# A change to a kernel

A Trainium2 kernel in Tile for eight cores. Each change is traced through the code before it is run; then its result is given, and at the end why.

## The inputs

From the reference program:

~~~python
kernel_name = 'mk_prb_d2_jaxref_r8_e7b4b1'
~~~

The reference program's inputs, by name, type and shape, before any split over the cores:

~~~text
L0_attn_x: bfloat16 [4, 1024, 128]
L0_attn_ln1_w: bfloat16 [128]
L0_attn_ln1_b: bfloat16 [128]
L0_attn_Wqk: bfloat16 [32, 128]
L0_attn_bqk: bfloat16 [32]
L0_attn_Wv: bfloat16 [256, 128]
L0_attn_bv: bfloat16 [256]
L0_attn_Wg: bfloat16 [256, 128]
L0_attn_bg: bfloat16 [256]
L0_attn_Wo: bfloat16 [128, 256]
L0_attn_bo: bfloat16 [128]
L0_attn_ln2_w: bfloat16 [128]
L0_attn_ln2_b: bfloat16 [128]
L0_attn_gamma: bfloat16 [4, 32]
L0_attn_beta: bfloat16 [4, 32]
L0_attn_pos_emb: bfloat16 [65]
L0_ffn_centroids: bfloat16 [64, 128]
L0_ffn_expert_biases: bfloat16 [64]
L0_ffn_Ws_up: bfloat16 [128, 64]
L0_ffn_Ws_down: bfloat16 [64, 128]
L0_ffn_W_up: bfloat16 [64, 128, 64]
L0_ffn_W_down: bfloat16 [64, 64, 128]
L1_attn_Wv: bfloat16 [128, 128]
L1_attn_bv: bfloat16 [128]
L1_attn_Wo: bfloat16 [128, 128]
L1_attn_bo: bfloat16 [128]
L1_ffn_gate_w: bfloat16 [8, 128]
L1_ffn_gate_b: bfloat16 [8]
L1_ffn_w0: bfloat16 [8, 256, 128]
L1_ffn_b0: bfloat16 [8, 256]
L1_ffn_w1: bfloat16 [8, 256, 128]
L1_ffn_b1: bfloat16 [8, 256]
L1_ffn_w2: bfloat16 [8, 128, 256]
L1_ffn_b2: bfloat16 [8, 128]
~~~

## The kernel

This version passes the check below. Parts that the changes do not touch are left out, as marked.

~~~python
from contextlib import ExitStack
import numpy as np
import ml_dtypes
from concourse import mybir, bass
from concourse.libnrt import PhysicalAddress, get_dma_mask_from_physical, logical_to_physical_core_id
BF = mybir.dt.bfloat16
HF = mybir.dt.float16
F32 = mybir.dt.float32
ACT = mybir.ActivationFunctionType
ALU = mybir.AluOpType
AX = mybir.AxisListType
EPS = 1e-5
# ... lines 13 to 26 left out
def _consts():
    c = np.zeros((128, 128 * 3 + 127), np.float32)
    c[:, 0:128] = np.eye(128)
    for m in range(128):
        h, d = divmod(m, 32)
# ... lines 32 to 55 left out
def kernel(tc, ins, outs):
    nc = tc.nc
    V, S, T, P = nc.vector, nc.scalar, nc.tensor, nc.gpsimd
    sp = nc.sync
# ... lines 60 to 62 left out
    H2 = range(2)
    EN = mybir.EngineType
    with tc.sbuf_pool(name="per", bufs=1) as per, tc.psum_pool(name="ps", bufs=2) as ps, ExitStack() as stp, ExitStack() as st0, ExitStack() as st1, ExitStack() as st2:
        l0 = st0.enter_context(tc.sbuf_pool(name="l0", bufs=1))
        pools = {"wk": l0, "sb": l0, "px": stp.enter_context(tc.psum_pool(name="px0", bufs=2))}
        def big(name, shape=(128, 2, 512), dt=F32):
            return pools["px"].tile(list(shape), dt, name=name, tag="big", bufs=2)
        def unit(name, shape=(128, 512), dt=F32):
            return pools["px"].tile(list(shape), dt, name=name, tag="unit", bufs=2)
        def tq32(name):
            return pools["px"].tile([128, 512], F32, name=name, tag="tq", bufs=2)
        def tp32(name):
            return ps.tile([128, 512], F32, name=name, tag="tp", bufs=2)
        def tpbf(name, shape, dt=BF):
            return ps.tile(shape, dt, name=name, tag="tp", bufs=2)
        def acc(name, shape=(128, 512)):
            return ps.tile(list(shape), F32, name=name, tag="acc", bufs=2)
        def keep(name, shape, dt=BF, bufs=1):
            return per.tile(list(shape), dt, name=name, bufs=bufs)
        def sb(name, shape, dt=BF):
            return pools["sb"].tile(list(shape), dt, name=name)
        def wkt(shape, dt, name, bufs=2):
            return pools["wk"].tile(list(shape), dt, name=name, bufs=bufs)
# ... lines 86 to 89 left out
        kvr = keep("kvr", [64, 256], HF)
        xall = keep("xall", [128, 2, 512])
        wup = sb("wup", [128, 64, 64])
# ... lines 93 to 97 left out
        sp.dma_start(out=x_sb[:].rearrange("p (s u) d -> p s u d", s=2), in_=ins["L0_attn_x"][0, :, :].rearrange("(s p u) d -> p s u d", s=2, u=2))
        cent = sb("cent", [64, 128])
        S.dma_start(out=cent[:], in_=ins["L0_ffn_centroids"][:, :])
        wupm = sb("wupm", [128, 8, 64])
        sp.dma_start(out=wupm[:], in_=ins["L0_ffn_W_up"][:, :, :].rearrange("e d f -> d e f"))
        eb = sb("eb", [128, 64])
        S.dma_start(out=eb[:], in_=ins["L0_ffn_expert_biases"][:].unsqueeze(0).to_broadcast([128, 64]))
        S.preload_act_table_set("silu_and_others")
        cst = keep("cst", [128, 128 * 3 + 127])
        sp.dma_start(out=cst[:], in_=cst_d[:, :])
        ident, perm, bsel = cst[:, 0:128], cst[:, 128:256], cst[:, 256:384]
        vrow = sb("vrow", [7, 128])
        S.dma_start(out=vrow[0:1, :], in_=ins["L0_attn_ln1_w"][:].unsqueeze(0))
        S.dma_start(out=vrow[1:2, :], in_=ins["L0_attn_ln1_b"][:].unsqueeze(0))
        S.dma_start(out=vrow[2:3, :], in_=ins["L0_attn_gamma"][:, :].rearrange("h d -> (h d)").unsqueeze(0))
        S.dma_start(out=vrow[3:4, :], in_=ins["L0_attn_beta"][:, :].rearrange("h d -> (h d)").unsqueeze(0))
        S.dma_start(out=vrow[4:6, :], in_=ins["L0_attn_bg"][:].rearrange("(c p) -> c p", c=2))
        S.dma_start(out=vrow[6:7, :].rearrange("p (a b) -> p a b", a=4), in_=ins["L0_attn_bqk"][:].unsqueeze(0).unsqueeze(1).to_broadcast([1, 4, 32]))
        wdnm = sb("wdnm", [128, 4, 128])
        wqkn = sb("wqkn", [32, 128])
        sp.dma_start(out=wqkn[:], in_=ins["L0_attn_Wqk"][:, :])
        wvn = sb("wvn", [128, 2, 128])
        sp.dma_start(out=wvn[:], in_=ins["L0_attn_Wv"][:, :].rearrange("(c p) d -> p c d", c=2))
        wgn = sb("wgn", [128, 2, 128])
        sp.dma_start(out=wgn[:], in_=ins["L0_attn_Wg"][:, :].rearrange("(c p) d -> p c d", c=2))
        pe_col = sb("pe_col", [33, 1])
        sp.dma_start(out=pe_col[:], in_=ins["L0_attn_pos_emb"][0:33].unsqueeze(1))
        rows = keep("rows", [128, 736])
        P.memset(rows[:].bitcast(mybir.dt.uint32), 0)
        sp.dma_start(out=rows[0:1, 32:288], in_=ins["L0_attn_bv"][:].unsqueeze(0))
        sp.dma_start(out=wdnm[:], in_=ins["L0_ffn_W_down"][:, :, :].rearrange("e f d -> (e f) d").rearrange("(k p) d -> p k d", p=128))
        rope = sb("rope", [128, 2, 512], HF)
        pid = sp.partition_id()
        sp.dma_start(out=rope[:], in_=rope_d[bass.ds((pid % 2) * 128, 128), :].rearrange("p (a n) -> p a n", a=2))
        wsu = sb("wsu", [128, 64])
        sp.dma_start(out=wsu[:], in_=ins["L0_ffn_Ws_up"][:, :])
        wsd = sb("wsd", [64, 128])
        sp.dma_start(out=wsd[:], in_=ins["L0_ffn_Ws_down"][:, :])
        won = sb("won", [128, 256])
        sp.dma_start(out=won[:], in_=ins["L0_attn_Wo"][:, :])
        sp.dma_start(out=rows[0:1, 608:736], in_=ins["L0_attn_ln2_b"][:].unsqueeze(0))
        wn = sb("wn", [128, 6, 128])
        ln2w = sb("ln2w", [128, 128])
        ld = {}
        sp.dma_start(out=wn[:, 2:4, :], in_=ins["L1_ffn_w1"][0, :, :].rearrange("(c p) d -> p c d", c=2))
        sp.dma_start(out=wn[:, 0:2, :], in_=ins["L1_ffn_w0"][0, :, :].rearrange("(c p) d -> p c d", c=2))
        sp.dma_start(out=wn[:, 4:6, :], in_=ins["L1_ffn_w2"][0, :, :].rearrange("d (c p) -> d c p", c=2))
        sp.dma_start(out=ln2w[:], in_=ins["L0_attn_ln2_w"][:].unsqueeze(0).to_broadcast([128, 128]))
        sp.dma_start(out=rows[0:1, 288:416], in_=ins["L0_attn_bo"][:].unsqueeze(0))
        def late_loads():
            ld["gb1"] = keep("gb1", [128, 8])
            sp.dma_start(out=ld["gb1"][:], in_=ins["L1_ffn_gate_b"][:].unsqueeze(0).to_broadcast([128, 8]))
            ld["gwn"] = sb("gwn", [8, 128])
            sp.dma_start(out=ld["gwn"][:], in_=ins["L1_ffn_gate_w"][:, :])
            ld["b01n"] = sb("b01n", [32, 128])
            sp.dma_start(out=ld["b01n"][0:16, :], in_=ins["L1_ffn_b0"][:, :].rearrange("e (c p) -> (e c) p", c=2))
            sp.dma_start(out=ld["b01n"][16:32, :], in_=ins["L1_ffn_b1"][:, :].rearrange("e (c p) -> (e c) p", c=2))
            ld["wv1n"] = sb("wv1n", [64, 128])
            sp.dma_start(out=ld["wv1n"][:], in_=ins["L1_attn_Wv"][:, :])
            ld["b2n"] = keep("b2n", [8, 128])
            sp.dma_start(out=ld["b2n"][:], in_=ins["L1_ffn_b2"][:, :])
            ld["bvb"] = keep("bvb", [128, 64])
            sp.dma_start(out=ld["bvb"][:], in_=ins["L1_attn_bv"][:].unsqueeze(0).to_broadcast([128, 64]))
            sp.dma_start(out=rows[0:1, 416:480], in_=ins["L1_attn_bv"][:].unsqueeze(0))
            sp.dma_start(out=rows[0:1, 480:608], in_=ins["L1_attn_bo"][:].unsqueeze(0))
            ld["wo1n"] = keep("wo1n", [128, 128])
            sp.dma_start(out=ld["wo1n"][:], in_=ins["L1_attn_Wo"][:, :])
# ... lines 165 to 167 left out
        P.memset(evw[:, 1024:2048], 0)
        mhalf = keep("mhalf", [128, 8], F32)
        P.memset(mhalf[:], -0.5)
        ones = keep("ones", [128, 512])
        P.memset(ones[:], 1.0)
        btab = sb("btab", [128, 128])
        P.memset(btab[:], -1e30)
        kvx = sb("kvx", [64, 256], HF)
        P.memset(kvx[:], 0.0)
        cc = st2.enter_context(tc.collective(replica_groups=GROUP, shared_outs=[kvr[:], xall[:], ev[:], wup[:], wdn[:]] + [w[:] for w in wl1], sems=8))
# ... lines 178 to 185 left out
        def spread(dst, src, sem):
            return cc.remote_dma_broadcast_einops(dst, src, remote_sem=cc.sems[sem], repeat="R p f -> S p R f")
        def transp(dst, src):
            T.transpose(dst, src, (idh[:] if src.dtype == HF else ident)[0:src.shape[0], 0:src.shape[0]])
        def ln_stats(src3, name, n=4):
            st = keep("st_" + name, [128, n, 6], F32)
            mv = keep("mv_" + name, [128, n, 2], F32)
            for t in range(n):
                V.bn_stats(st[:, t, :], src3[:, t, :])
            for t in range(n):
                V.bn_aggr(mv[:, t, :], st[:, t, :])
            return mv
        def rstd_of(mv, name, n=4):
            ve = keep("ve_" + name, [128, n], F32)
            V.tensor_scalar(ve[:], mv[:, :, 1], 1.0, EPS, ALU.mult, ALU.add)
            rs = keep("rs_" + name, [128, n], F32)
            P.tensor_tensor(rs[:], ve[:], mhalf[:, 0:n], ALU.pow)
            return rs
        mv0 = ln_stats(x_sb, "l0", 4)
        rs0 = rstd_of(mv0, "l0", n=4)
        ve0b = sb("ve0b", [128, 4], F32)
        V.tensor_scalar(ve0b[:], mv0[:, :, 1], 1.0 + EPS, EPS * EPS, ALU.mult, ALU.add)
        rs0b = sb("rs0b", [128, 4], F32)
        P.tensor_tensor(rs0b[:], ve0b[:], mhalf[:, 0:4], ALU.pow)
        n_up = spread(wup[:].rearrange("p (r e) f -> p r (e f)", r=8), wupm[:].rearrange("p e f -> p (e f)"), 3)
        idf = keep("idf", [128, 128], F32)
        V.tensor_copy(idf[:], ident)
        idh = keep("idh", [128, 128], HF)
        V.tensor_copy(idh[:], ident)
        def warm(n):
            dm = unit("dm")
            for _ in range(n):
                T.matmul(dm[:], warmt[:, 0:128], warmt[:], start=True, stop=True)
        pw = tpbf("pw0", [128, 8, 128])
        warm(7)
        transp(pw[:, 0, 0:64], cent[:])
# ... lines 222 to 229 stand in the diff
        pts = [acc("pt_xn0"), acc("pt_xn1")]
        for t in range(4):
            V.tensor_scalar(xn32[:, t, :], x_sb[:, t, :], mv0[:, t, 0:1], rs0[:, t:t + 1], ALU.subtract, ALU.mult)
            T.transpose(pts[t // 2][:, 128 * (t % 2):128 * (t % 2) + 128], xn32[:, t, :], idf[:])
# ... lines 234 to 239 stand in the diff
            if t == 1:
                cc.wait_inc(cc.sems[3], n_up, acquire=[wup[:]])
        n_dn = spread(wdn[:].rearrange("p (r e) f -> p r (e f)", r=8), wdnm[:].rearrange("p e f -> p (e f)"), 4)
        warm(3)
# ... lines 244 to 288 stand in the diff
            for j in range(4):
# ... lines 290 to 296 stand in the diff
        msk, wsel, wsum, wrec = r2([128, 2, 64], F32, "msk"), r2([128, 2, 64], F32, "wsel"), r2([128, 2], F32, "wsum"), r2([128, 2], F32, "wrec")
        cw, cwT = r2([128, 2, 64], HF, "cw"), r2([128, 256], HF, "cwT")
        for h in H2:
            P.memset(cwT[h][64:128, :], 0.0)
        vcol = sb("vcol", [128, 7], F32)
        wqkT = sb("wqkT", [128, 4, 32])
        x1T = sb("x1T", [128, 512], HF)
        wvgT = sb("wvgT", [128, 4, 128])
        wvT, wgT = wvgT[:, 0:2, :], wvgT[:, 2:4, :]
        vr = sb("vr", [1, 127])
        toe = nc.dram_tensor("toe", [64, 127], BF)
        toe_view = toe[:, :].rearrange("a b -> (a b)")[63:63 + 64 * 126].rearrange("(i j) -> i j", j=126)[:, 0:64]
# ... lines 309 to 316 stand in the diff
        pw1 = tpbf("pw1", [128, 6, 128])
        transp(pw1[:, 5, 0:7], vrow[:])
        transp(pw1[:, 4, 0:32], wqkn[:])
        for c in H2:
# ... lines 321 to 333 stand in the diff
        for t in H2:
            for h in H2:
                V.match_replace(repl[h][:, t, :], top8[h][:, t, :], biased[h][:, t, :], -3.0e38)
        for h in H2:
            V.tensor_tensor(msk[h][:], repl[h][:], biased[h][:], ALU.not_equal)
        for h in H2:
            V.scalar_tensor_tensor(wsel[h][:], th[h][:], 1.0, msk[h][:], ALU.add, ALU.mult)
        for h in H2:
            V.reduce_sum(wsum[h][:], wsel[h][:], AX.X)
        for h in H2:
            V.tensor_scalar(wsum[h][:], wsum[h][:], 2e-8, None, ALU.add)
        for h in H2:
# ... lines 346 to 364 stand in the diff
            cwb[h, q] = wkt([128, 16, 256], HF, "cwb", bufs=3)
            for a in H2:
                src = cw_d[h][:, :].rearrange("(k a) n -> a k n", a=2)[a:a + 1, 16 * q:16 * q + 16, :].to_broadcast([64, 16, 256])
                sp.dma_start(out=cwb[h, q][64 * a:64 * a + 64, :, :], in_=src)
        cw_load(0, 1)
        for a in H2:
            sp.dma_start(out=btab[64 * a:64 * a + 64, 64 * a:64 * a + 64], in_=toe_view)
        cw_load(1, 0)
        cw_load(1, 1)
        late_loads()
        b2n, bvb, gb1 = ld["b2n"], ld["bvb"], ld["gb1"]
        hh = sb("hh", [128, 512], HF)
        vtok = sb("vtok", [128, 4, 256], HF)
        r1 = sb("r1", [128, 512], HF)
        r2_ = sb("r2_", [128, 512], HF)
# ... lines 380 to 392 stand in the diff
            T.matmul(phs[:], perm, hh[:], start=True, stop=True)
            P.tensor_tensor(r1[:], hh[:], rope[:, 0, :], ALU.mult)
            st["phs"] = phs
        def g_rope():
# ... lines 397 to 407 stand in the diff
            for b in range(4):
                T.matmul(psq[:, 128 * b:128 * b + 128], rb[0:32, 128 * b:128 * b + 128], ra[0:32, 128 * b:128 * b + 128], start=False, stop=True, skip_group_check=True)
# ... lines 410 to 428 stand in the diff
            for c in H2:
                transp(pw[:, c, :], won[:, 128 * c:128 * c + 128])
            woT = sb("woT", [128, 2, 128])
            S.copy(woT[:], pw[:])
            st["woT"] = woT
        kvs = sb("kvs", [64, 256], HF)
        og = sb("og", [128, 2, 512], HF)
        def g_out(c):
            if c == 0:
# ... lines 438 to 444 stand in the diff
        def g_proj():
            woT = st["woT"]
            pyt = tp32("py")
            py = pyt[:].rearrange("p (t d) -> p t d", t=4)
            for t in range(4):
                for c in range(2):
                    T.matmul(py[:, t, :], og[:, c, 256 * (t // 2):256 * (t // 2) + 256].rearrange("e (p u) -> e u p", u=2)[:, t % 2, :], woT[:, c, :], start=(c == 0), stop=False)
                T.matmul(py[:, t, :], ones[:, 0:128], rows[:, 288:416], start=False, stop=True)
            mvy = ln_stats(py, "y")
            st["rsy"] = rstd_of(mvy, "y")
            for t in range(4):
                V.scalar_tensor_tensor(ylw[:, t, :], py[:, t, :], mvy[:, t, 0:1], ln2w[:], ALU.subtract, ALU.mult)
        x1 = keep("x1", [128, 4, 128], F32)
        xb32 = keep("xb32", [128, 4, 128], F32)
        xbT = keep("xbT", [128, 512])
        xbT32 = keep("xbT32", [128, 512], F32)
        gbc = [keep("gbc%d" % h, [128, 8, 256]) for h in H2]
        wgT8 = keep("wgT8", [8, 512])
        wg_d = [nc.dram_tensor("wg_d%d" % h, [8, 256], BF) for h in H2]
        bcol = keep("bcol", [128, 32], F32)
        gwT = keep("gwT", [128, 8], F32)
        wvT1 = keep("wvT1", [128, 64])
        wvp = keep("wvp", [128, 8, 32])
        bvp = keep("bvp", [1, 8, 32])
        bvc = keep("bvc", [128, 2], F32)
        wop = keep("wop", [128, 16, 4, 32])
        woT1 = keep("woT1", [128, 16, 128])
        vaug = keep("vaug", [128, 8, 8, 32])
        wm = [sb("wm%d" % k, [128, 2, 128]) for k in range(3)]
        n_w = {}
        def w_prep(k):
            pw = tpbf("pwl", [128, 2, 128])
            for j in H2:
                transp(pw[:, j, :], wn[:, 2 * k + j, :])
            S.copy(wm[k][:], pw[:])
            n_w[k] = spread(wl1[k][:].rearrange("p e j h -> p e (j h)"), wm[k][:].rearrange("p j h -> p (j h)"), 5 + k)
        def w_wait(k):
            cc.wait_inc(cc.sems[5 + k], n_w[k], acquire=[wl1[k][:]])
        def l1_small(ld):
            pw = tpbf("pw2", [128, 8, 128])
            transp(pw[:, 0, 0:32], ld["b01n"][:])
            transp(pw[:, 1, 0:8], ld["gwn"][:])
            transp(pw[:, 2, 0:64], ld["wv1n"][:])
# ... lines 488 to 490 left out
        def l1_pool(ld):
            P.memset(bvp[:], 0.0)
            P.tensor_copy(bvp[:, :, 0:8], rows[0:1, 416:480].rearrange("p (h j) -> p h j", j=8))
            P.memset(wvp[:], 0.0)
            P.tensor_copy(wvp[:, :, 0:8], wvT1[:].rearrange("p (h j) -> p h j", j=8))
            P.memset(vaug[:].rearrange("p a b c -> p (a b c)").bitcast(mybir.dt.uint32), 0)
            P.memset(vaug[:, :, :, 8:9], 1.0)
        def l1_pool2(ld):
            P.memset(wop[:].rearrange("p a b c -> p (a b c)").bitcast(mybir.dt.uint32), 0)
            P.tensor_copy(wop[:, :, :, 0:8], ld["wo1n"][:].rearrange("p (q j) -> p q j", j=8).unsqueeze(2).to_broadcast([128, 16, 4, 8]))
        def l1_bias():
            pbv = tp32("pbv")
            for s in H2:
                T.matmul(pbv[:, s:s + 1], bvp[:, 4 * s:4 * s + 4, :].rearrange("p a b -> p (a b)"), ones[0:1, 0:1], start=True, stop=True)
            V.tensor_copy(bvc[:], pbv[:, 0:2])
        def wo_prep(hlf):
            pw = tpbf("pw3", [128, 8, 128])
            for j in range(8):
                transp(pw[:, j, :], wop[:, 8 * hlf + j, :, :].rearrange("p a b -> p (a b)"))
            V.tensor_copy(woT1[:, 8 * hlf:8 * hlf + 8, :], pw[:])
        def l1_norm_a(h):
            for t in H2:
                V.scalar_tensor_tensor(x1[:, 2 * h + t, :], ylw[:, 2 * h + t, :], st["rsy"][:, 2 * h + t:2 * h + t + 1], yffs[h][:, t, :], ALU.mult, ALU.add)
            mv1 = ln_stats(x1[:, 2 * h:2 * h + 2, :], "l1%d" % h, 2)
            st["mv1"], st["rs1"] = mv1, rstd_of(mv1, "l1%d" % h, n=2)
        def l1_norm_b(h):
            mv1, rs1 = st["mv1"], st["rs1"]
            pt = tp32("pt_xb")
            for t in H2:
                V.tensor_scalar(xb32[:, 2 * h + t, :], x1[:, 2 * h + t, :], mv1[:, t, 0:1], rs1[:, t:t + 1], ALU.subtract, ALU.mult)
                T.transpose(pt[:, 128 * t:128 * t + 128], xb32[:, 2 * h + t, :], idf[:])
            S.copy(xbT[:, 256 * h:256 * h + 256], pt[:, 0:256])
            V.tensor_copy(xbT32[:, 256 * h:256 * h + 256], pt[:, 0:256])
        def l1_router(h, gb1):
# ... lines 525 to 529 left out
            V.tensor_tensor(lg[:], lgv, gb1[:].unsqueeze(1).to_broadcast([128, 2, 8]), ALU.add)
# ... lines 531 to 536 left out
            S.activation(dt_[:], df[:], ACT.Tanh, scale=0.5)
            m1 = keep("m1%d" % h, [128, 2, 8], F32)
            V.tensor_tensor(m1[:], lg[:], srt[:, :, 0:1].to_broadcast([128, 2, 8]), ALU.is_equal)
            m2 = keep("m2%d" % h, [128, 2, 8], F32)
            V.tensor_tensor(m2[:], lg[:], srt[:, :, 1:2].to_broadcast([128, 2, 8]), ALU.is_ge)
            wlo = keep("wlo%d" % h, [128, 2, 1], F32)
            V.tensor_scalar(wlo[:], dt_[:], -0.5, 0.5, ALU.mult, ALU.add)
            V.tensor_tensor(m1[:], m1[:], dt_[:].to_broadcast([128, 2, 8]), ALU.mult)
            V.tensor_tensor(m2[:], m2[:], wlo[:].to_broadcast([128, 2, 8]), ALU.mult)
            wg8 = keep("wg8%d" % h, [128, 2, 8])
            V.tensor_tensor(wg8[:], m1[:], m2[:], ALU.add)
            pt = tpbf("pt_wg", [8, 256])
            for t in H2:
                transp(pt[:, 128 * t:128 * t + 128], wg8[:, t, :])
            V.tensor_copy(wgT8[:, 256 * h:256 * h + 256], pt[:])
            sp.dma_start(out=wg_d[h][:, :], in_=wgT8[:, 256 * h:256 * h + 256])
            sp.dma_start(out=gbc[h][:], in_=wg_d[h][:, :].unsqueeze(0).to_broadcast([128, 8, 256]))
        g1s, g2s, ats, p0s = {}, {}, {}, {}
        def f_up(n):
            h, q = divmod(n, 4)
            xs = xbT[:, 256 * h:256 * h + 256]
            g1s[n] = keep("g1", [128, 4, 256], bufs=6)
            for i in H2:
                ph1 = unit("ph1", (128, 2, 256))
                for j in H2:
                    T.matmul(ph1[:, j, :], w1T[:, 2 * q + i, j, :], xs, start=True, stop=True)
                for j in H2:
                    m = 2 * i + j
                    S.activation(g1s[n][:, m, :], ph1[:, j, :], ACT.Silu, bias=bcol[:, 16 + 4 * q + m:17 + 4 * q + m])
        def f_gate(n):
            h, q = divmod(n, 4)
            g2s[n] = keep("g2", [128, 4, 256], bufs=3)
            eng = V if n in (0, 3, 6) else P
            eng.tensor_tensor(g2s[n][:].rearrange("p (e c) n -> p e c n", c=2), g1s[n][:].rearrange("p (e c) n -> p e c n", c=2),
                              gbc[h][:, 2 * q:2 * q + 2, :].unsqueeze(2).to_broadcast([128, 2, 2, 256]), ALU.mult)
        def f_lin(n):
            h, q = divmod(n, 4)
            xs = xbT[:, 256 * h:256 * h + 256]
            ats[n] = keep("at", [128, 4, 256], bufs=3)
            for i in H2:
# ... lines 577 to 579 left out
                for j in (2 * i, 2 * i + 1):
                    V.scalar_tensor_tensor(ats[n][:, j, :], ph0[:, 256 * (j % 2):256 * (j % 2) + 256], bcol[:, 4 * q + j:4 * q + j + 1], g2s[n][:, j, :], ALU.add, ALU.mult)
        def f_init():
            y1 = acc("y1", (128, 4, 128))
            for t in range(4):
                T.matmul(y1[:, t, :], ones[:, 0:128], rows[:, 480:608], start=(t == 0), stop=False, skip_group_check=True)
            st["y1"] = y1
        def f_bias(h):
            for t in H2:
                T.matmul(st["y1"][:, 2 * h + t, :], wgT8[:, 256 * h + 128 * t:256 * h + 128 * t + 128], b2n[:], start=False, stop=False, skip_group_check=True)
        def f_down(n):
            h, q = divmod(n, 4)
            for j in range(4):
                for t in range(2):
                    T.matmul(st["y1"][:, 2 * h + t, :], ats[n][:, j, 128 * t:128 * t + 128], w2T[:, 2 * q + j // 2, j % 2, :],
                             start=False, stop=(q == 3 and j == 3), skip_group_check=True)
        pT = keep("pT", [128, 2, 2, 512])
        def heads(s, hf, eng):
            pp = tp32("pp")
            T.matmul(pp[:], wvp[:, 4 * s:4 * s + 4, :].rearrange("p a b -> p (a b)"), xall[:, hf, :], start=True, stop=True)
            if eng is S:
                S.activation(pT[:, s, hf, :], pp[:], ACT.Identity, bias=bvc[:, s:s + 1])
            else:
                V.tensor_scalar(pT[:, s, hf, :], pp[:], bvc[:, s:s + 1], None, ALU.add)
        def values(hf):
            pvt = tp32("pvt")
            pv4 = pvt[:, 0:256].rearrange("p (k n) -> p k n", k=4)
            for t in range(4):
# ... lines 608 to 688 stand in the diff
        w_wait(0)
        w_wait(2)
        l1_norm_b(1)
        for arm in tc.SwitchCoreId([EN.Pool], n=512):
            r = arm.logical % 8
            _, pa, m = _peer(arm, r ^ 1)
            cc.remote_dma(xall[:, r % 2, :], xbT[:], remote_sem=cc.sems[1], pid=pa.pnc, routing_id=pa.rid, dma_engine_mask=m)
            P.tensor_copy(xall[:, r % 2, :], xbT[:])
            cc.wait_inc(cc.sems[1], bin(m).count("1"), acquire=[xall[:]])
        f_gate(0)
        f_up(4)
        l1_router(1, gb1)
        f_gate(1)
        f_lin(0)
        f_up(5)
        f_gate(2)
        f_down(0)
        f_lin(1)
        heads(0, 0, V)
        heads(0, 1, V)
        f_gate(3)
        f_up(6)
        values(0)
        values(1)
        f_down(1)
        f_lin(2)
        f_gate(4)
        f_up(7)
# ... lines 717 to 722 left out
        def f_done():
            f_down(7)
            V.tensor_tensor(base[:], st["y1"][:], x1[:], ALU.add)
        pre = S.preload_act_table_set("natural_log_exp_and_others")
        st0.close()
        stp.close()
        pools["px"] = stp.enter_context(tc.psum_pool(name="px1", bufs=2, reuse_waits="tile"))
        l1 = st0.enter_context(tc.sbuf_pool(name="l1", bufs=1, reuse_waits="tile"))
# ... lines 731 to 745 left out
        def scores(step, u):
# ... lines 747 to 750 left out
            for (i, j0, n) in chunks[ci]:
                for g in (2 * u, 2 * u + 1):
                    T.matmul(sc[:, g % 2, off:off + 128 * n], pTs[32 * g:32 * g + 32, 128 * i:128 * i + 128],
                             pTs[32 * g:32 * g + 32, 128 * j0:128 * (j0 + n)], start=True, stop=True, tile_position=(32 * g, 0),
                             skip_group_check=True)
                off += 128 * n
            S.activation(Es[s][:, 2 * u:2 * u + 2, ci, :], sc[:], ACT.Exp, scale=sc_inv)
        avs = {}
        def av_of(s):
            if s not in avs:
                avs[s] = [acc("av0"), acc("av1")]
            return avs[s]
        def av_direct(s, ci):
            av = av_of(s)
            off = 0
            for (i, j0, n) in chunks[ci]:
                j = j0
                while j < j0 + n:
                    je = min(j0 + n, 4 if j < 4 else 8)
                    o = off + 128 * (j - j0)
                    for g in range(4):
                        T.matmul(av[j // 4][32 * g:32 * g + 32, 128 * (j % 4):128 * (j % 4) + 128 * (je - j)],
                                 vaug[:, i, 4 * s + g, :], Es[s][:, g, ci, o:o + 128 * (je - j)],
                                 start=(i == 0), stop=(i == 7), tile_position=(0, 32 * g), skip_group_check=True)
                    j = je
                off += 128 * n
        def flip(s, grp):
            ptt = tpbf("ptt", [128, 2, 4, 128])
            for r, (i, j) in enumerate(grp):
                cj, off = where[(i, j)]
                for g in range(4):
                    transp(ptt[:, r, g, :], Es[s][:, g, cj, off:off + 128])
            ET = wkt([128, 2, 4, 128], BF, "ET", bufs=8)
            V.tensor_copy(ET[:, 0:len(grp)], ptt[:, 0:len(grp)])
            return ET
        def av_flip(s, grp, ET):
            av = av_of(s)
            for r, (i, j) in enumerate(grp):
                for g in range(4):
                    T.matmul(av[i // 4][32 * g:32 * g + 32, 128 * (i % 4):128 * (i % 4) + 128],
                             vaug[:, j, 4 * s + g, :], ET[:, r, g, :], start=False, stop=(j == 7), tile_position=(0, 32 * g), skip_group_check=True)
        osbs = {}
        def norm_a(s):
            for hf in range(2):
                osbs[s, hf] = wkt([128, 512], BF, "osb")
                if s == 0 or hf == 1:
                    V.tensor_scalar(osbs[s, hf][:], av_of(s)[hf][:], SHRINK, None, ALU.mult)
                else:
                    S.mul(osbs[s, hf][:], av_of(s)[hf][:], SHRINK)
        def norm_b(s):
            for hf in range(2):
# ... lines 802 to 804 left out
                lns = wkt([128, 512], F32, "lns")
                S.activation(lns[:], pss[:], ACT.Ln)
                rc = wkt([128, 512], BF, "rc")
                S.activation(rc[:], lns[:], ACT.Exp, scale=-1.0)
                for u in range(2):
                    V.tensor_tensor(onrm[:, s, u, :, hf, :, :].rearrange("p x s2 y -> p s2 y x"),
                                    osb.rearrange("p (s2 u y x) -> p u s2 y x", s2=2, u=2, y=8)[:, u],
                                    rc[:].rearrange("p (s2 u y x) -> p u s2 y x", s2=2, u=2, y=8)[:, u], ALU.mult)
        flag = {}
        def guard_a():
            flag["sq"] = wkt([128, 64, 8], F32, "sq", bufs=1)
            va = vaug[:].rearrange("p k h j -> p (k h) j")[:, :, 0:8]
            P.tensor_tensor(flag["sq"][:], va, va, ALU.mult)
        def guard_b():
            n2 = wkt([128, 64], F32, "n2", bufs=1)
            V.reduce_sum(n2[:], flag["sq"][:], AX.X)
            flag["nm"] = wkt([128, 1], F32, "nm", bufs=1)
# ... lines 822 to 825 left out
        def guard_d():
            gm = wkt([1, 1], F32, "gm", bufs=1)
            V.reduce_max(gm[:], flag["pm"][0:1, 0:128], AX.X)
            flag["gi"] = wkt([1, 1], mybir.dt.int32, "gi", bufs=1)
# ... lines 830 to 832 left out
        def exact_attention():
            osf = wkt([128, 2, 1024], BF, "osf", bufs=1)
            with tc.For_i(0, 1024, 128) as q0:
                for s in range(2):
                    pTs = pT[:, s, :, :].rearrange("p a b -> p (a b)")
                    qt = wkt([128, 128], BF, "qt")
                    V.tensor_copy(qt[:], pTs[:, bass.ds(q0, 128)])
                    avx = acc("avx")
                    for g in range(4):
                        sc = big("scx")
                        for k in range(2):
                            T.matmul(sc[:, k, :], qt[32 * g:32 * g + 32, :], pTs[32 * g:32 * g + 32, 512 * k:512 * k + 512],
                                     start=True, stop=True, tile_position=(32 * g, 0), skip_group_check=True)
                        scf = sc[:].rearrange("p a b -> p (a b)")
                        mx = wkt([128, 1], F32, "mx")
                        V.reduce_max(mx[:], scf, AX.X)
                        V.tensor_scalar(mx[:], mx[:], -sc_inv, None, ALU.mult)
                        Ex = wkt([128, 1024], BF, "Ex")
                        S.activation(Ex[:], scf, ACT.Exp, scale=sc_inv, bias=mx[:])
                        px = tpbf("px", [128, 8, 128])
                        for k in range(8):
                            transp(px[:, k, :], Ex[:, 128 * k:128 * k + 128])
                        Ext = wkt([128, 8, 128], BF, "Ext")
                        V.tensor_copy(Ext[:], px[:])
                        for k in range(8):
                            T.matmul(avx[32 * g:32 * g + 32, 0:128], vaug[:, k, 4 * s + g, :], Ext[:, k, :], start=(k == 0), stop=(k == 7),
                                     tile_position=(0, 32 * g), skip_group_check=True)
# ... lines 860 to 870 left out
        l1_pool2(ld)
        fresh, avq = [], []
        slot = 0
# ... lines 874 to 920 left out
        for qi in range(16):
            w0, u = qi // 2, qi % 2
            for g in range(4):
                T.matmul(pw_[g // 2][:, g % 2, 0:128], woT1[32 * g:32 * g + 8, qi, :],
                         onv[32 * g:32 * g + 8, :, u, :, w0, :], start=(qi == 0), stop=(qi == 15), tile_position=(32 * g, 0),
                         skip_group_check=True)
        yT = sb("yT", [128, 4, 4, 32])
        for k in range(2):
            dst = yT[:, :, 2 * k:2 * k + 2, :].rearrange("e t g w -> e g t w")
            src = pw_[k][:, :, 0:128].rearrange("e g (t w) -> e g t w", t=4)
            if k == 0:
                S.copy(dst, src)
# ... lines 933 to 935 left out
        for t in range(4):
            transp(pf[:, t, :], yT[:, t, :, :].rearrange("e g w -> e (g w)"))
# ... lines 938 to 951 left out
        sp.dma_start(out=out[:, :, :].rearrange("b (h p u) d -> p (b h) (u d)", h=4, u=2), in_=ev[:].rearrange("p r (s f) -> p (r s) f", s=2))
~~~

## The check

Each version is built for the chip and then run in the instruction-level simulator with its race detector on. The run must end, and the outputs must be finite and agree with the reference within bounds. A version can fail by a data race, a semaphore race, a deadlock, NaN or inf, wrong values, a read of memory that it has not written, or a refusal by the build. The simulator fills memory that was never written with NaN and refuses most reads of bytes that still belong to an earlier tile. Tile gives a tile its slot at its first write; tiles of one tag take their slots in the order in which the code first writes them, while other ready work may be reordered; a deadlock over slots is found when the kernel is built.

## Change 1, to the kernel above

~~~diff
--- before.py
+++ after.py
@@ -222,8 +222,6 @@
         warm(3)
         centT = sb("centT", [128, 64], F32)
         V.tensor_copy(centT[:], pw[:, 0, 0:64])
-        sel = sb("sel", [128, 32, 64])
-        S.copy(sel[:], ident[:, 0:32].unsqueeze(2).to_broadcast([128, 32, 64]))
         xn32 = sb("xn32", [128, 4, 128], F32)
         xnT32 = sb("xnT32", [128, 512], F32)
         xnT = sb("xnT", [128, 512], HF)
@@ -234,6 +232,8 @@
         for h in H2:
             V.tensor_copy(xnT32[:, 256 * h:256 * h + 256], pts[h][:, 0:256])
             S.copy(xnT[:, 256 * h:256 * h + 256], pts[h][:, 0:256])
+        sel = sb("sel", [128, 32, 64])
+        V.tensor_copy(sel[:], ident[:, 0:32].unsqueeze(2).to_broadcast([128, 32, 64]))
         xh = sb("xh", [128, 4, 128], HF)
         for t in range(4):
             P.tensor_scalar(xh[:, t, :], x_sb[:, t, :], mv0[:, t, 0:1], rs0b[:, t:t + 1], ALU.subtract, ALU.mult)
@@ -244,45 +244,56 @@
         affs = [acc("aff%d" % h, (128, 2, 64)) for h in H2]
         for t in range(4):
             T.matmul(affs[t // 2][:, t % 2, :], xnT32[:, 128 * t:128 * t + 128], centT[:], start=True, stop=True)
-        yffs, hss, hws = {}, {}, {}
+        yffs, hss, hws, st = {}, {}, {}, {}
         cwb = {}
         cw_d = [nc.dram_tensor("cw_d%d" % h, [64, 256], HF) for h in H2]
         def shared_up(h):
-            yffs[h] = acc("yff%d" % h, (128, 2, 128))
             psh = tp32("psh")
             T.matmul(psh[0:64, 0:256], wsu[:], xnT[:, 256 * h:256 * h + 256], start=True, stop=True)
-            hsh = wkt([64, 256], HF, "hsh")
-            S.activation(hsh[:], psh[0:64, 0:256], ACT.Silu)
-            return hsh
-        def shared_down(h, hsh):
+            st["psh"] = psh
+        def shared_act(h):
+            st["hsh"] = wkt([64, 256], HF, "hsh")
+            S.activation(st["hsh"][:], st["psh"][0:64, 0:256], ACT.Silu)
+        def shared_down(h):
+            hsh = st["hsh"]
+            yffs[h] = acc("yff%d" % h, (128, 2, 128))
             for t in range(2):
                 T.matmul(yffs[h][:, t, :], ident, x_sb[:, 2 * h + t, :], start=(t == 0), stop=False, skip_group_check=True)
                 T.matmul(yffs[h][:, t, :], ones[:, 0:128], rows[:, 608:736], start=False, stop=False, skip_group_check=True)
                 T.matmul(yffs[h][:, t, :], hsh[:, 128 * t:128 * t + 128], wsd[:], start=False, stop=False, skip_group_check=True)
-        def up(k, i):
+        pus = {}
+        def U(k, n=2):
+            for i in ((0, 1) if n == 2 else (n,)):
+                h, q = divmod(k, 8)
+                pus[k, i] = unit("pu", (128, 2, 256))
+                for j in H2:
+                    kk = 4 * q + 2 * i + j
+                    T.matmul(pus[k, i][:, j, :], wup[:, 2 * kk:2 * kk + 2, :].rearrange("p a b -> p (a b)"), xnT[:, 256 * h:256 * h + 256], start=True, stop=True)
+        def H(k, n=2):
+            for i in ((0, 1) if n == 2 else (n,)):
+                if i == 0:
+                    hss[k] = wkt([128, 4, 256], HF, "hs", bufs=11)
+                S.activation(hss[k][:, 2 * i:2 * i + 2, :].rearrange("p a b -> p (a b)"), pus[k, i][:].rearrange("p a b -> p (a b)"), ACT.Silu)
+        def UH(k):
+            for i in H2:
+                U(k, i)
+                H(k, i)
+        pcs = {}
+        def PC(k):
             h, q = divmod(k, 8)
-            pu = unit("pu", (128, 2, 256))
-            for j in H2:
-                kk = 4 * q + 2 * i + j
-                T.matmul(pu[:, j, :], wup[:, 2 * kk:2 * kk + 2, :].rearrange("p a b -> p (a b)"), xnT[:, 256 * h:256 * h + 256], start=True, stop=True)
-            if i == 0:
-                hss[k] = wkt([128, 4, 256], HF, "hs", bufs=8)
-            S.activation(hss[k][:, 2 * i:2 * i + 2, :].rearrange("p a b -> p (a b)"), pu[:].rearrange("p a b -> p (a b)"), ACT.Silu)
-        def ups(k):
-            up(k, 0)
-            up(k, 1)
-        def mul_ps(k):
-            h, q = divmod(k, 8)
-            hws[k] = wkt([128, 4, 256], HF, "hw", bufs=4)
             for i in H2:
                 pc = tq32("pc")
                 for j in H2:
                     kk = 4 * q + 2 * i + j
                     T.matmul(pc[:, 256 * j:256 * j + 256], sel[:, 2 * kk:2 * kk + 2, :].rearrange("p a b -> p (a b)"), cwT[h][:], start=True, stop=True)
-                V.tensor_tensor(hws[k][:, 2 * i:2 * i + 2, :], hss[k][:, 2 * i:2 * i + 2, :], pc[:].rearrange("p (a b) -> p a b", a=2), ALU.mult)
+                pcs[k, i] = pc
+        def M(k):
+            hws[k] = hss[k]
+            for i in H2:
+                V.tensor_tensor(hws[k][:, 2 * i:2 * i + 2, :], hss[k][:, 2 * i:2 * i + 2, :], pcs[k, i][:].rearrange("p (a b) -> p a b", a=2), ALU.mult)
         def mul(k, eng):
             h, q = divmod(k, 8)
-            hws[k] = wkt([128, 4, 256], HF, "hw", bufs=4)
+            hws[k] = hss[k]
             eng.tensor_tensor(hws[k][:], hss[k][:], cwb[h, q // 4][:, 4 * (q % 4):4 * (q % 4) + 4, :], ALU.mult)
         def down(k):
             h, q = divmod(k, 8)
@@ -290,7 +301,6 @@
                 kk = 4 * q + j
                 for t in range(2):
                     T.matmul(yffs[h][:, t, :], hws[k][:, j, 128 * t:128 * t + 128], wdn[:, kk, :], start=False, stop=(kk == 31), skip_group_check=True)
-        st = {}
         def r2(shape, dt, name):
             return [wkt(shape, dt, name) for h in H2]
         biased, th, top8, repl = r2([128, 2, 64], F32, "biased"), r2([128, 2, 64], F32, "th"), r2([128, 2, 8], F32, "top8"), r2([128, 2, 64], F32, "repl")
@@ -309,8 +319,11 @@
         for h in H2:
             V.tensor_tensor(biased[h][:], affs[h][:], eb[:].unsqueeze(1).to_broadcast([128, 2, 64]), ALU.add)
             S.activation(th[h][:], affs[h][:], ACT.Tanh, scale=0.5)
-        ups(0)
-        up(1, 0)
+        U(0)
+        H(0, 0)
+        U(1, 0)
+        H(0, 1)
+        H(1, 0)
         pxh = tpbf("pt_xh", [128, 512], HF)
         for t in range(4):
             transp(pxh[:, 128 * t:128 * t + 128], xh[:, t, :])
@@ -321,13 +334,15 @@
             transp(pw1[:, c, :], wvn[:, c, :])
         for c in H2:
             transp(pw1[:, 2 + c, :], wgn[:, c, :])
-        up(1, 1)
+        U(1, 1)
+        H(1, 1)
         S.copy(vcol[:], pw1[:, 5, 0:7])
         S.copy(wqkT[:], pw1[:, 4, 0:32].unsqueeze(1).to_broadcast([128, 4, 32]))
         S.activation(x1T[:].rearrange("d (s p u) -> d s u p", s=2, u=2), pxh[:].rearrange("d (s u p) -> d s u p", s=2, u=2),
                      ACT.Identity, scale=vcol[:, 0:1], bias=vcol[:, 1:2])
         S.copy(wvgT[:], pw1[:, 0:4, :])
-        ups(2)
+        U(2)
+        H(2)
         for t in H2:
             for h in H2:
                 V.max(top8[h][:, t, :], biased[h][:, t, :])
@@ -346,19 +361,19 @@
             V.reciprocal(wrec[h][:], wsum[h][:])
         for h in H2:
             V.tensor_tensor(cw[h][:], wsel[h][:], wrec[h][:].unsqueeze(2).to_broadcast([128, 2, 64]), ALU.mult)
-        pcw = ps.tile([64, 512], HF, name="pt_cw", tag="acc", bufs=2)
-        for h in H2:
-            for t in H2:
-                transp(pcw[:, 256 * h + 128 * t:256 * h + 128 * t + 128], cw[h][:, t, :])
-        for h in H2:
-            V.tensor_copy(cwT[h][0:64, :], pcw[:, 256 * h:256 * h + 256])
-            sp.dma_start(out=cw_d[h][:, :], in_=cwT[h][0:64, :])
         pb = tp32("pb")
         T.matmul(pb[0:1, 0:127], pe_col[:], cst[0:33, 384:511], start=True, stop=True)
         pq = tp32("pq")
         T.matmul(pq[:], wqkT[:].rearrange("p a b -> p (a b)"), x1T[:], start=True, stop=True)
         qk = sb("qk", [128, 512], HF)
         S.activation(qk[:], pq[:], ACT.Silu, bias=vcol[:, 6:7])
+        pcw = ps.tile([64, 512], HF, name="pt_cw", tag="acc", bufs=2)
+        for h in H2:
+            for t in H2:
+                transp(pcw[:, 256 * h + 128 * t:256 * h + 128 * t + 128], cw[h][:, t, :])
+        for h in H2:
+            V.tensor_copy(cwT[h][0:64, :], pcw[:, 256 * h:256 * h + 256])
+            sp.dma_start(out=cw_d[h][:, :], in_=cwT[h][0:64, :])
         V.tensor_copy(vr[:], pb[0:1, 0:127])
         sp.dma_start(out=toe[:, :].unsqueeze(0), in_=vr[:].unsqueeze(1).to_broadcast([1, 64, 127]))
         def cw_load(h, q):
@@ -380,13 +395,12 @@
         ra = sb("ra", [64, 512], HF)
         rb = sb("rb", [64, 512], HF)
         gate = sb("gate", [128, 2, 512], HF)
-        def g_v():
-            for i in H2:
-                pv = unit("pv", (128, 2, 256))
-                for b in H2:
-                    T.matmul(pv[:, b, :], x1T[:, 256 * i + 128 * b:256 * i + 128 * b + 128], wvT.rearrange("p a b -> p (a b)"), start=True, stop=False)
-                    T.matmul(pv[:, b, :], ones[:, 0:128], rows[:, 32:288], start=False, stop=True)
-                S.activation(vtok[:, 2 * i:2 * i + 2, :].rearrange("p a b -> p (a b)"), pv[:].rearrange("p a b -> p (a b)"), ACT.Silu)
+        def PV(i):
+            pv = unit("pv", (128, 2, 256))
+            for b in H2:
+                T.matmul(pv[:, b, :], x1T[:, 256 * i + 128 * b:256 * i + 128 * b + 128], wvT.rearrange("p a b -> p (a b)"), start=True, stop=False)
+                T.matmul(pv[:, b, :], ones[:, 0:128], rows[:, 32:288], start=False, stop=True)
+            S.activation(vtok[:, 2 * i:2 * i + 2, :].rearrange("p a b -> p (a b)"), pv[:].rearrange("p a b -> p (a b)"), ACT.Silu)
         def g_hh():
             V.tensor_scalar(hh[:], qk[:], vcol[:, 2:3], vcol[:, 3:4], ALU.mult, ALU.add)
             phs = tp32("phs")
@@ -397,11 +411,10 @@
             V.tensor_tensor(r2_[:], st["phs"][:], rope[:, 1, :], ALU.mult)
             V.tensor_tensor(ra[:], r1[0:64, :], r2_[0:64, :], ALU.add)
             V.tensor_tensor(rb[:], r1[64:128, :], r2_[64:128, :], ALU.add)
-        def g_gate():
-            for c in range(2):
-                pg = unit("pg")
-                T.matmul(pg[:], wgT[:, c, :], x1T[:], start=True, stop=True)
-                S.activation(gate[:, c, :], pg[:], ACT.Silu, bias=vcol[:, 4 + c:5 + c])
+        def g_gate(c):
+            pg = unit("pg")
+            T.matmul(pg[:], wgT[:, c, :], x1T[:], start=True, stop=True)
+            S.activation(gate[:, c, :], pg[:], ACT.Silu, bias=vcol[:, 4 + c:5 + c])
         def g_quad():
             psq = tp32("psq")
             T.matmul(psq[:], ident, btab[:].unsqueeze(1).to_broadcast([128, 4, 128]), start=True, stop=False, skip_group_check=True)
@@ -410,19 +423,22 @@
             pt = tpbf("pt_lk", [128, 4, 32], HF)
             for b in range(4):
                 T.transpose(pt[:, b, :], rb[32:64, 128 * b:128 * b + 128], idh[32:64, 32:64], tile_position=(32, 0))
-            lktok = sb("lktok", [128, 4, 32], HF)
-            S.mul(lktok[:], pt[:], 1.0 / 16.0)
-            att2 = sb("att2", [128, 4, 128], HF)
-            psv = psq[:].rearrange("p (a b) -> p a b", a=4)
-            att = sb("att", [128, 4, 128], F32)
-            S.activation(att[:], psv, ACT.Relu)
-            V.tensor_tensor(att2[:], psv, att[:], ALU.mult)
-            st["lktok"], st["att2"] = lktok, att2
+            st["psq"], st["plk"] = psq, pt
+        lktok = sb("lktok", [128, 4, 32], HF)
+        att = sb("att", [128, 4, 128], F32)
+        att2 = sb("att2", [128, 4, 128], HF)
+        def g_quad_act():
+            S.mul(lktok[:], st["plk"][:], 1.0 / 16.0)
+            S.activation(att[:], st["psq"][:].rearrange("p (a b) -> p a b", a=4), ACT.Relu)
+        def g_att2():
+            V.tensor_tensor(att2[:], st["psq"][:].rearrange("p (a b) -> p a b", a=4), att[:], ALU.mult)
         def g_kv():
             pkv = tp32("pkv")
             for b in range(4):
-                T.matmul(pkv[32:64, 0:256], st["lktok"][:, b, :], vtok[:, b, :], start=(b == 0), stop=(b == 3), tile_position=(0, 32))
-            S.copy(kvx[32:64, :], pkv[32:64, 0:256])
+                T.matmul(pkv[32:64, 0:256], lktok[:, b, :], vtok[:, b, :], start=(b == 0), stop=(b == 3), tile_position=(0, 32))
+            st["pkv"] = pkv
+        def g_kvx():
+            S.copy(kvx[32:64, :], st["pkv"][32:64, 0:256])
             swap_send(kvr[:], kvx[:], 0)
         def g_wo():
             pw = tpbf("pwo", [128, 2, 128])
@@ -438,7 +454,7 @@
                 V.tensor_tensor(kvs[32:64, :], kvx[32:64, :], kvr[32:64, :], ALU.add)
             po = tp32("po")
             for b in range(4):
-                T.matmul(po[:, 128 * b:128 * b + 128], vtok[:, b, 128 * c:128 * c + 128], st["att2"][:, b, :], start=(b == 0), stop=False, skip_group_check=True)
+                T.matmul(po[:, 128 * b:128 * b + 128], vtok[:, b, 128 * c:128 * c + 128], att2[:, b, :], start=(b == 0), stop=False, skip_group_check=True)
             T.matmul(po[:], kvs[32:64, 128 * c:128 * c + 128], ra[32:64, :], start=False, stop=True, skip_group_check=True, tile_position=(32, 0))
             V.tensor_tensor(og[:, c, :], po[:], gate[:, c, :], ALU.mult)
         ylw = sb("ylw", [128, 4, 128], F32)
@@ -608,81 +624,101 @@
                 T.matmul(pv4[:, t, :], xall[:, hf, 128 * t:128 * t + 128], wvT1[:], start=True, stop=True)
             V.tensor_tensor(vaug[:, 4 * hf:4 * hf + 4, :, 0:8], pv4.rearrange("p k (h j) -> p k h j", j=8),
                             bvb[:].rearrange("p (h j) -> p h j", j=8).unsqueeze(1).to_broadcast([128, 4, 8, 8]), ALU.add)
-        mul_ps(0)
-        ups(3)
+        PC(0)
+        U(3, 0)
+        M(0)
+        H(3, 0)
+        U(3, 1)
+        H(3, 1)
         g_hh()
-        mul_ps(1)
-        g_v()
+        PC(1)
+        PV(0)
+        PV(1)
+        M(1)
         g_rope()
-        hsh = shared_up(0)
-        ups(4)
-        mul_ps(2)
+        UH(4)
+        PC(2)
+        M(2)
+        g_gate(0)
+        g_gate(1)
+        shared_up(0)
+        shared_act(0)
+        PC(3)
+        UH(5)
         g_quad()
-        shared_down(0, hsh)
-        ups(5)
+        U(6, 0)
+        M(3)
+        H(6, 0)
+        g_quad_act()
+        U(6, 1)
+        H(6, 1)
+        g_att2()
+        mul(5, P)
+        U(7, 0)
+        g_kv()
+        H(7, 0)
+        g_kvx()
         cc.wait_inc(cc.sems[4], n_dn, acquire=[wdn[:]])
-        g_kv()
+        shared_down(0)
+        U(7, 1)
+        H(7, 1)
+        mul(4, V)
         down(0)
-        mul_ps(3)
-        g_gate()
+        UH(8)
+        mul(6, V)
         down(1)
-        ups(6)
         g_wo()
-        mul(4, V)
-        mul(5, P)
         down(2)
-        ups(7)
+        UH(9)
+        mul(7, V)
+        down(3)
         w_prep(1)
-        mul(6, V)
-        down(3)
-        ups(8)
+        UH(10)
         swap_wait(kvr[:], 0)
-        mul(7, V)
-        hsh = shared_up(1)
+        mul(8, P)
         down(4)
+        shared_up(1)
+        shared_act(1)
+        down(5)
+        g_out(0)
+        UH(11)
+        g_out(1)
+        down(6)
+        shared_down(1)
         w_prep(0)
-        ups(9)
-        g_out(0)
-        g_out(1)
-        mul(8, P)
-        down(6)
-        shared_down(1, hsh)
+        mul(9, V)
+        down(7)
+        UH(12)
+        g_proj()
+        mul(10, V)
         w_prep(2)
-        ups(10)
-        down(5)
-        down(7)
-        g_proj()
+        down(9)
+        UH(13)
         l1_small(ld)
-        mul(9, V)
-        ups(11)
-        down(9)
+        l1_norm_a(0)
         down(8)
-        mul(10, V)
-        l1_norm_a(0)
         mul(11, P)
-        ups(12)
+        mul(12, V)
+        UH(14)
+        l1_norm_b(0)
         down(10)
-        mul(12, V)
-        l1_norm_b(0)
-        ups(13)
         mul(13, V)
         down(12)
-        ups(14)
+        UH(15)
         l1_router(0, gb1)
+        w_wait(1)
         mul(14, V)
-        w_wait(1)
+        down(11)
         f_init()
-        down(11)
-        ups(15)
-        l1_pool(ld)
+        f_up(0)
         down(13)
         mul(15, V)
-        f_up(0)
+        f_up(1)
+        l1_pool(ld)
         down(14)
+        f_up(2)
         l1_bias()
-        f_up(1)
         down(15)
-        f_up(2)
         f_up(3)
         l1_norm_a(1)
         f_bias(0)
~~~

### Trace

1. Hunks in order.
 - `sel` leaves ScalarE before `xn32` and becomes a VectorE copy after `xnT`; its shape [128, 32, 64] is kept.
 - `st` is created earlier. `shared_up/down` split into up, act and down, and `yff` (tag `acc`) is now made in `shared_down`.
 - `up/ups/mul_ps` become `U/H/UH/PC/M`, over tags `unit`, `tq` and `hs` (bufs 8 to 11). Tag `hw` is gone, and `hws[k] = hss[k]` multiplies in place.
 - The old `st = {}` goes.
 - First uses become `U(0)`, `H(0,0)`, `U(1,0)`, `H(0,1)`, `H(1,0)`, later `U(1,1)`/`H(1,1)` and `U(2)`/`H(2)`.
 - `pcw` (tag `acc`), the `cwT` copies and the `cw_d` stores move below `pb`, `pq` and `qk`.
 - `g_v` becomes `PV(i)`, and `g_gate` takes `c`.
 - `g_quad` splits into three, with `lktok`, `att` and `att2` hoisted. `g_kv` splits off `g_kvx`. `g_out` reads `att2` directly.
 - The main schedule is rewritten, moving waits on sems[4], `swap_wait` and `w_wait(1)`.

2. `sel`. Its source is `ident[:, 0:32]`, loaded by the `cst` DMA, and the destination is bf16 SBUF. One tensor input with an inner step of zero is a plain VectorE copy. The first reader is `PC(0)`. The largest index is k=3, i=1, j=1: kk=15, so the slice is 30:32 of 32. Writer precedes reader and bounds hold.

3. `st`. Could a later reset erase `psh` or `hsh`? The second `st = {}` is deleted, and `ln_stats` has its own local `st`. `shared_act(1)` replaces `st["hsh"]` only after `shared_down(0)` has used the first, and `shared_down(1)` follows `shared_act(1)`. Each half therefore gets its own `hsh`. The new names `H`, `U` and `M` do not overwrite `V, S, T, P` or `H2`.

4. Tag `unit`, two slots. `U(0)` takes both. `U(1,0)` needs `pus[0,0]` free, and `H(0,0)` is written before it. `U(1,1)` needs `pus[0,1]`, read by `H(0,1)`. `U(2)` needs both of k=1, read by `H(1,0)` and `H(1,1)`. In the schedule `U(3,0)` follows `H(2)`, and `U(6,0)` has its `H(6,0)` before `U(6,1)`. `U(7,0)` is outstanding only across `g_kv`, which uses `tp`. `PV`, `g_gate` and `f_up` each contain their reader. No point has a third live tile.

5. Tag `tq`, two slots. `PC(k)` takes both, so the next `PC` waits for the reads in `M(k)`. The order is PC0, M0, PC1, M1, PC2, M2, PC3, M3. `PC(3)` stays open across `UH(5)`, `g_quad` and `U(6,0)`, none of which takes `tq`. No cycle arises.

6. Tag `tp`, two slots. `pxh` and `pw1` are emptied by the `vcol`, `wqkT`, `x1T` and `wvgT` copies before `pb` and `pq`. `pb` is read by `vr` and `pq` by `qk`. `phs` is then written, and `g_rope` reads it before `shared_up(0)`. `psh` is read by `shared_act(0)`. `g_quad` next takes two tiles, `psq` and `pt_lk`.
 Is either held too long? `g_quad_act` reads `pt_lk` and `psq`, `g_att2` reads `psq`, and only then does `g_kv` take `pkv`. `g_kvx` reads `pkv` before `g_wo` takes another. `shared_up(1)` is followed at once by `shared_act(1)`. `g_out`, `w_prep`, `g_proj`, `l1_small`, `l1_norm_b` and `l1_router` read their tiles internally. At most two live tiles.

7. Tag `acc`, two slots. After `aff0` and `aff1`, the order of first writes is `pcw`, `yff0`, `yff1`, `y1`. The affinities are consumed by `biased` and `th` before `pcw`. `yff1` is written in `shared_down(1)`, long after the two `cwT` copies emptied `pcw`. `y1` in `f_init` needs `yff0`, last read by `l1_norm_a(0)`, which precedes `f_init`. That read needs `down(0..7)` and `g_proj`, all earlier. The tag closes.

8. Accumulation in `yff`. Per the Trainium skill's PSUM page, `first_mm` clears the bits of the whole bank, so only one start may occur. `start=(t == 0)` is on the first matmul alone; the t=1 columns then have clear bits and are overwritten. `shared_down(0)` precedes `down(0)`, and `shared_down(1)` precedes `down(9)`, the first of h=1. The h=0 order ends with `down(7)`. The h=1 order is 9, 8, 10, 12, 11, 13, 14, 15. kk=31 comes last in both, and all sixteen appear once.

9. In-place multiply. Does `M` or `mul` overwrite something still needed? The pre-product is read only by the multiply itself, and output and input have the same address and pattern. The skill's warning on 2-port VectorE modes concerns partial overlap of a single-source op, whereas this is an exact-overlap two-tensor op, so no element is overwritten ahead of its own read. Both halves of `hss[k]` are written before each multiply: `H(7,1)` before `mul(7, V)`, `UH(5)` before `mul(5, P)`, and `UH(15)` before `mul(15, V)`. `M(0..3)` and `mul(4..15)` each occur once, before their `down`. `cwb` has keys (0,1), (1,0), (1,1), which cover k=4..15; k=0..3 use `cwT`.

10. `hs` slots. With 11 slots, tile 11 needs tile 0 free, and `down(0)` comes well before `UH(11)`. Tile 12 needs `down(1)`, 13 needs `down(2)`, 14 `down(3)`, 15 `down(4)`; all are earlier. Space: 11 x 2048 B = 22 KiB replaces (8+4) x 2048 B = 24 KiB, so it shrinks.

11. `pcw` move. `cw` is written above it. `cw_d` is still stored before the `cw_load` reads, and `cwT` rows 64:128 keep their memset. `PC(0)` comes after. Nothing between needs `cwT`.

12. Attention reads. `PV(0)`, `PV(1)` fill `vtok` before `g_kv` and `g_out`. `g_gate(0)`, `g_gate(1)` fill `gate`. `lktok` is written by `g_quad_act` and read by `g_kv`; `att2` is written by `g_att2` and read by `g_out`. `g_wo` precedes `g_proj`. Each name is written first.

13. Semaphores. `g_kvx` now sends on sem 0 before the wait on sems[4]. Could cores block each other? The spread for sems[4] is issued far earlier on every core, and the swap increments a different index, so neither wait takes the other's count. The body of `swap_send` is left out. `swap_wait(kvr[:], 0)` still precedes `g_out(0)`, and the wait for `wdn` still precedes `down(0)`. `w_prep` keeps the order 1, 0, 2. `w_wait(1)` follows all three sends and precedes `f_up(0)`. On GpSimd, `mul(5, P)` sits before the swap but needs only `hss[5]` and `cwb[0,1]`, neither of which depends on a peer's swap. The later `mul(8, P)` waits behind the swap only for a send every core has already issued.

14. Layer-1 moves. `l1_small` precedes `f_up(0)`, which needs `bcol`. `l1_norm_b(0)` writes `xbT` before it. `l1_pool` precedes `l1_bias`, which reads `bvp`, and `vaug` is cleared well before `values`. `g1` has six buffers, and only four tiles exist before the first `f_gate`.

15. Forecast. No fault was met. The riskiest access is the in-place `hss` product under a shared rotating tag; it closes on `bufs=11` with `down(0)` ahead of `UH(11)`. The split PSUM tiles `psq` and `pt_lk` close on `g_att2()` ahead of `g_kv()`. The left-out swap body is the remaining uncertainty. The version is expected to pass.

Verdict before the run: it passes the check (chance of passing: 88 in 100).

### Result

The version passed the check.

## Why change 1 passed

A near version deadlocked:

~~~text
concourse.bass_interp.DeadlockException: Deadlock detected!
Tile hw_542 (needed by I-543, InstTensorTensor from kernel.py::297) is waiting for a slot of tag 'hw' (without tag= or offset=, a tile's tag is its name) of pool 'l0' (bufs=4); all of that tag's slots are held by hw_436, hw_467, hw_488, hw_530.
If the tiles on a line above must be live at the same time, raise bufs= for their tag or give some of them another tag.
Core 0, ins I-555, BassTileSwitchBlock from kernel.py::179 deadlocked waiting for instruction I-543, InstTensorTensor from kernel.py::297 to start in instruction I-555
[cut]
~~~

From that version to this one:

~~~diff
--- before.py
+++ after.py
@@ -273,5 +273,5 @@
             for i in ((0, 1) if n == 2 else (n,)):
                 if i == 0:
-                    hss[k] = wkt([128, 4, 256], HF, "hs", bufs=8)
+                    hss[k] = wkt([128, 4, 256], HF, "hs", bufs=11)
                 S.activation(hss[k][:, 2 * i:2 * i + 2, :].rearrange("p a b -> p (a b)"), pus[k, i][:].rearrange("p a b -> p (a b)"), ACT.Silu)
         def UH(k):
@@ -289,10 +289,10 @@
                 pcs[k, i] = pc
         def M(k):
-            hws[k] = wkt([128, 4, 256], HF, "hw", bufs=4)
+            hws[k] = hss[k]
             for i in H2:
                 V.tensor_tensor(hws[k][:, 2 * i:2 * i + 2, :], hss[k][:, 2 * i:2 * i + 2, :], pcs[k, i][:].rearrange("p (a b) -> p a b", a=2), ALU.mult)
         def mul(k, eng):
             h, q = divmod(k, 8)
-            hws[k] = wkt([128, 4, 256], HF, "hw", bufs=4)
+            hws[k] = hss[k]
             eng.tensor_tensor(hws[k][:], hss[k][:], cwb[h, q // 4][:, 4 * (q % 4):4 * (q % 4) + 4, :], ALU.mult)
         def down(k):
~~~

The riskiest point is `mul(5, P)`, scheduled before `g_kvx()` and before any `down`. In the near version `M` and `mul` took a tile of tag `hw`, `bufs=4`. `M(0)` to `M(3)` are its first four writers, so `mul(5, P)` needs a fifth slot. Line 297 is the multiply in `mul`, counted from the hunk header. `mul(5, P)` is the only `mul` written before `g_kvx()`, and the message numbers I-543 before the block I-555, so with I-555 as the block of that send I-543 is that call and the four holders are the `M` tiles. The first release is the last read in `down(0)`, written after `g_kvx()`.

I-555, a switch block from line 179 (left out), waits for I-543 to start. It is likely the arm of `swap_send(kvr[:], kvx[:], 0)`. The block is then stuck behind I-543, I-543 waits for a slot, and the slot waits for `down(0)` beyond the block. The message states the full tag and the block's wait for I-543; the printed schedule puts `down(0)` after `g_kvx()`. The body of the block is not printed.

Here `hws[k] = hss[k]` removes the tag, so the multiply asks for no slot. Tag `hs` peaks at 8 live tiles (0 to 7, then 1 to 8 after `down(0)`), within 11. In the earlier kernel only `mul_ps(0)` to `mul_ps(2)` preceded `g_kv()`, so three of the four `hw` slots were in use there.

The trace in hindsight. The forecast was right. Steps 9 and 10 decided it: the in-place product and the `hs` slots. One sentence of step 13 is not supported: that `mul(8, P)` waits behind the swap for a send that every core has already issued. By default `cc.wait_inc` executes nothing and holds no engine; this core's later accesses of the acquired buffer wait, and `mul(8, P)` does not touch `kvr`. Unless the left-out `swap_wait` asks for a blocking wait, that multiply does not wait for the swap's count at all. The forecast does not rest on it. Recounted: 11 x 2048 B is 22 KiB against 12 x 2048 B, 24 KiB; tile 11 needs `down(0)` and tile 15 `down(4)`; the h=1 order is as listed. The trace never named the risk that the near run shows, a fifth product tile before `down(0)`; step 13 met `mul(5, P)` before the swap and listed its needs correctly, but did not tie this to the removed `hw` tag. Step 13 leaned on the left-out swap bodies, and step 14 on the left-out writer of `bcol`. The pass settles the doubt about the swap body in the simulator; no chip run is shown.

To carry over. When a schedule moves several producers of a rotating tag ahead of their first consumer, count the slots in use at each switch block, and check that no multiply queued before the block needs a slot that only a later reader, itself waiting for work behind the block, frees.
